# A change to a kernel

A Trainium2 kernel in Tile for eight cores. Each change is traced through the code before it is run; then its result is given, and at the end why.

## The inputs

From the reference program:

~~~python
kernel_name = 'mk_vit_tower_cls_d1_tok_img1024_r4_543267'
~~~

The reference program's inputs, by name, type and shape, before any split over the cores:

~~~text
x: bfloat16 [32, 3, 96, 96]
cls_tok: bfloat16 [1, 1, 256]
L0_tok_cls_token: bfloat16 [1, 1, 256]
L0_tok_cls_pos_embedding: bfloat16 [1, 1, 256]
L0_tok_ln1_g: bfloat16 [768]
L0_tok_ln1_b: bfloat16 [768]
L0_tok_W: bfloat16 [768, 256]
L0_tok_bias: bfloat16 [256]
L0_tok_ln2_g: bfloat16 [256]
L0_tok_ln2_b: bfloat16 [256]
L0_attn_W: bfloat16 [768, 256]
L0_attn_b: bfloat16 [768]
L0_ffn_centroids: bfloat16 [8, 256]
L0_ffn_ln_g: bfloat16 [8, 256]
L0_ffn_ln_b: bfloat16 [8, 256]
L0_ffn_w1: bfloat16 [8, 1024, 256]
L0_ffn_b1: bfloat16 [8, 1024]
L0_ffn_w2: bfloat16 [8, 256, 1024]
L0_ffn_b2: bfloat16 [8, 256]
~~~

## The kernel

This version passes the check below. Lines that stand in the diff are not repeated here, as marked.

~~~python
import numpy as np
import ml_dtypes
from concourse import mybir
import concourse.bass as bass
BF = mybir.dt.bfloat16
F32 = mybir.dt.float32
FR = mybir.dt.float32r
F16 = mybir.dt.float16
OP = mybir.AluOpType
ACTF = mybir.ActivationFunctionType
AX = mybir.AxisListType
G8 = [list(range(8))]
CORES = ("core_a", "core_b", "hbm")
EPS = 1e-5
CAP = 48
NB = CAP // 16
T = 38
def input_shard_spec():
    return {
        "x": (CORES, None, None, None),
        "L0_ffn_ln_g": (CORES, None),
        "L0_ffn_ln_b": (CORES, None),
        "L0_ffn_w1": (CORES, None, None),
        "L0_ffn_b1": (CORES, None),
        "L0_ffn_w2": (CORES, None, None),
        "L0_ffn_b2": (CORES, None),
# ... lines 27 to 38 stand in the diff
    valid = t_of < T
    for i in range(2):
        pe[64 * i + 2:64 * i + 38] = pe36
    nd = np.zeros((2, 128), np.float32)
    for b in range(2):
        nd[b] = valid & ((t_of >= 2) | ((b == 0) & (i_of == 0)))
    dup = lambda b, p: t_of[p] < 2 and not (b == 0 and i_of[p] == 0)
    L = np.zeros((3, 128, 128), np.float32)
    for li, (bs, bd) in enumerate(((0, 0), (0, 1), (1, 1))):
        for p in range(128):
            if not valid[p]:
                continue
            if dup(bd, p):
                if t_of[p] == 1 and bs == 0:
                    L[li, 0, p] = 1.0
                continue
            for q in range(128):
                if nd[bs, q] and (bs < bd or q < p):
                    L[li, q, p] = 1.0
# ... lines 58 to 68 stand in the diff
    patch = (t_of >= 2) & valid
    ind[0, 0:128] = patch
    ind[1, 128:256] = patch
# ... lines 72 to 83 stand in the diff
    ins = {k: v[(slice(None),) * len(v.shape)] for k, v in ins.items()}
    out = outs[0][:, :, :]
    cb_np, cf_np, io_np = _consts()
    cb_d = nc.inline_tensor(cb_np, name="cbf")
# ... lines 88 to 133 stand in the diff
        nc.sync.dma_start(out=io[:], in_=io_d[:, :])
# ... lines 135 to 202 stand in the diff
        WT = sb([128, 2, 768], BF, "WT")
        for c in range(2):
            wps = ps1([128, 768], BF, f"wps{c}")
# ... lines 206 to 224 stand in the diff
        cenc = sb([8, 256], F32, "cenc")
        V.tensor_scalar(cenc[:], cen[:], cenm[:], None, OP.subtract)
        cTp = ps1([128, 2, 8], F32, "cTp")
        for c in range(2):
# ... lines 229 to 415 stand in the diff
        for c in range(2):
            dp = ps1([128, 8 * CAP], F32, f"dp{c}")
            for b in range(2):
                PE.matmul(dp[:], lhsT=xn[b][:, c * 128:(c + 1) * 128], rhs=Pm[b][:], start=(b == 0), stop=(b == 1))
            dst = send[:, :, c * CAP:(c + 1) * CAP]
            src = dp[:].rearrange("p (e j) -> p e j", j=CAP)
            if c == 0:
                V.tensor_copy(dst, src)
            else:
                S.copy(dst, src)
        recv = sb([128, 8, FW], BF, "recv")
        with tc.collective(replica_groups=G8, shared_outs=[recv[:]], sems=1) as cc:
# ... lines 428 to 447 stand in the diff
            else:
                S.activation(hv, fp[:], ACTF.Relu, bias=fb1f[:, f:f + 1])
# ... lines 450 to 456 stand in the diff
                V.tensor_copy(ysend[:, k], yp[:])
            else:
                S.copy(ysend[:, k], yp[:])
        yr = sb([128, NB, 256], BF, "yr")
        with tc.collective(replica_groups=G8, shared_outs=[yr[:]], sems=1) as cc:
# ... lines 462 to 481 stand in the diff
~~~

## The check

Each version is built for the chip and then run in the instruction-level simulator with its race detector on. The run must end, and the outputs must be finite and agree with the reference within bounds. A version can fail by a data race, a semaphore race, a deadlock, NaN or inf, wrong values, a read of memory that it has not written, or a refusal by the build. The simulator fills memory that was never written with NaN and refuses most reads of bytes that still belong to an earlier tile. Tile gives a tile its slot at its first write; tiles of one tag take their slots in the order in which the code first writes them, while other ready work may be reordered; a deadlock over slots is found when the kernel is built.

## Change 1, to the kernel above

~~~diff
--- before.py
+++ after.py
@@ -27,12 +27,11 @@
     }
 def _consts():
     pos = np.arange(36)
-    wx, hy = pos // 6, pos % 6
+    hy, wx = pos // 6, pos % 6
     omega = (1.0 / np.float32(10000.0) ** (np.arange(64, dtype=np.float32) / np.float32(63))).astype(np.float32)
     xx = wx[:, None].astype(np.float32) * omega[None]
     yy = hy[:, None].astype(np.float32) * omega[None]
     pe36 = np.concatenate([np.sin(xx), np.cos(xx), np.sin(yy), np.cos(yy)], 1)
-    order = np.concatenate([[0, 1], 2 + hy * 6 + wx])
     pe = np.zeros((128, 256), np.float32)
     t_of = np.arange(128) % 64
     i_of = np.arange(128) // 64
@@ -58,11 +57,12 @@
     mask = np.zeros((128, T), np.float32)
     maskt = np.zeros((128, T), np.float32)
     delta = np.zeros((128, T), np.float32)
+    s_of = np.arange(T)
     for p in range(128):
         t = t_of[p]
         if t < T:
-            mask[p] = np.where(order[None, :] > order[t], -1e30, 0.0)
-            maskt[p] = np.where(order[t] > order[None, :], -1e30, 0.0)
+            mask[p] = np.where(s_of > t, -1e30, 0.0)
+            maskt[p] = np.where(t > s_of, -1e30, 0.0)
             delta[p, t] = 1.0
     bones = (i_of[:, None] == i_of[None, :]).astype(np.float32)
     ind = np.zeros((128, 256), np.float32)
@@ -72,12 +72,16 @@
     ind[2, 128:256] = t_of == 0
     ind[3, 128:256] = t_of == 1
     ind[4, 128:256] = t_of == 1
-    cb = np.concatenate([np.eye(128), L[0], L[1], L[2], bones, ind, mask, maskt, delta, nd[0][:, None], nd[1][:, None]], 1)
+    row0 = np.zeros((128, 256), np.float32)
+    row0[0, 0:128] = 1.0
+    row0[0, 128:256] = ~valid
+    e256 = np.tile(256.0 * np.arange(8), (128, 1))
+    cb = np.concatenate([np.eye(128), ind, row0, mask, maskt, delta, bones, L[0], L[1], L[2], nd[0][:, None], nd[1][:, None], e256], 1)
     kmask = np.zeros((128, 4), np.float32)
     for p in range(128):
         kmask[p, (p % 64) // 16] = 1.0
-    cf = np.concatenate([pe, kmask, nd.T, np.tile(8.0 - np.arange(8), (128, 1)), np.tile(CAP * np.arange(8.0), (128, 1)), np.eye(128)], 1)
-    io = np.tile(np.arange(8 * CAP), (128, 1))
+    cf = np.concatenate([pe, kmask, (nd.T - 1.0) * 1e4, np.tile(8.0 - np.arange(8), (128, 1)), np.eye(128)], 1)
+    io = np.tile((256 * np.arange(8)[:, None] + np.arange(CAP)[None]).reshape(-1), (128, 1))
     return cb.astype(ml_dtypes.bfloat16), cf.astype(np.float32), io.astype(np.float16)
 def kernel(tc, ins, outs):
     nc = tc.nc
@@ -88,46 +92,51 @@
     cf_d = nc.inline_tensor(cf_np, name="cf32")
     io_d = nc.inline_tensor(io_np, name="cio")
     V, S, P, PE = nc.vector, nc.scalar, nc.gpsimd, nc.tensor
-    with tc.sbuf_pool(name="sb", bufs=1) as pool, tc.psum_pool(name="ps", bufs=4) as pp:
+    with tc.sbuf_pool(name="sb", bufs=1) as pool, tc.psum_pool(name="ps", bufs=8) as pp:
         def sb(shape, dt, name):
             return pool.tile(shape, dt, name=name)
         def ps1(shape, dt, name):
             return pp.tile(shape, dt, name=name, tag="g")
-        def ps2(name):
-            return pp.tile([128, 2, 512], F32, name=name, tag="s2", bufs=2)
         xt = sb([72, 16, 96], BF, "xt")
         xw = sb([72, 6, 16, 16], BF, "xw")
         idb = sb([128, 128], BF, "idb")
         W = sb([128, 2, 3, 256], BF, "W")
         NCB = cb_np.shape[1]
-        cb = sb([128, NCB], BF, "cb")
+        cb = sb([128, NCB - 128], BF, "cb")
         cf = sb([128, cf_np.shape[1]], F32, "cf")
         io = sb([128, 8 * CAP], F16, "io")
         wq = sb([128, 6, 256], BF, "wq")
         w1 = sb([128, 8, 256], BF, "w1")
         w2 = sb([128, 2, 1024], BF, "w2")
-        g1 = sb([128, 2, 3], BF, "g1")
-        b1v = sb([128, 2, 3], BF, "b1v")
+        gb1 = sb([128, 2, 2, 3], BF, "gb1")
         vec5 = sb([5, 256], BF, "vec5")
-        rows = sb([1, 1280], BF, "rows")
+        rows = sb([128, 1280], BF, "rows")
         cen = sb([8, 256], BF, "cen")
         fgb = sb([128, 2, 2], BF, "fgb")
         fb1 = sb([128, 8], BF, "fb1")
+        zb = sb([128, 512], BF, "zb")
+        onesr = sb([128, 128], FR, "onesr")
+        xT = sb([128, 6, 4, 64], FR, "xT")
+        xsq = sb([128, 6, 4, 64], FR, "xsq")
+        gW = sb([128, 6, 258], FR, "gW")
+        V.memset(zb[:], 0.0)
+        V.memset(rows[:], 0.0)
+        S.dma_start(out=gb1[:, 0], in_=ins["L0_tok_ln1_g"].rearrange("(a q c) -> q a c", a=2, c=3))
         nc.sync.dma_start(out=xt[:], in_=ins["x"].rearrange("b c (h p) w -> (b c h) p w", p=16))
-        nc.scalar.dma_start(out=idb[:], in_=cb_d[:, 0:128])
+        nc.sync.dma_start(out=idb[:], in_=cb_d[:, 0:128])
         nc.sync.dma_start(out=W[:], in_=ins["L0_tok_W"].rearrange("(a q c) d -> q a c d", a=2, c=3))
-        nc.scalar.dma_start(out=g1[:], in_=ins["L0_tok_ln1_g"].rearrange("(a q c) -> q a c", a=2, c=3))
-        nc.scalar.dma_start(out=b1v[:], in_=ins["L0_tok_ln1_b"].rearrange("(a q c) -> q a c", a=2, c=3))
-        nc.sync.dma_start(out=cb[:], in_=cb_d[:, :])
+        S.dma_start(out=gb1[:, 1], in_=ins["L0_tok_ln1_b"].rearrange("(a q c) -> q a c", a=2, c=3))
+        S.preload_act_table_set("natural_log_exp_and_others")
+        nc.sync.dma_start(out=cb[:], in_=cb_d[:, 128:NCB])
+        nc.sync.dma_start(out=wq[:], in_=ins["L0_attn_W"].rearrange("(n p) c -> p n c", p=128))
         nc.sync.dma_start(out=cf[:], in_=cf_d[:, :])
-        nc.scalar.dma_start(out=rows[:, 0:256], in_=ins["L0_tok_bias"].unsqueeze(0))
-        nc.scalar.dma_start(out=vec5[0:1], in_=ins["L0_tok_ln2_g"].unsqueeze(0))
-        nc.scalar.dma_start(out=vec5[1:2], in_=ins["L0_tok_ln2_b"].unsqueeze(0))
-        nc.scalar.dma_start(out=vec5[2:3], in_=ins["cls_tok"][0])
-        nc.scalar.dma_start(out=vec5[3:4], in_=ins["L0_tok_cls_token"][0])
-        nc.scalar.dma_start(out=vec5[4:5], in_=ins["L0_tok_cls_pos_embedding"][0])
-        nc.sync.dma_start(out=wq[:], in_=ins["L0_attn_W"].rearrange("(n p) c -> p n c", p=128))
-        nc.sync.dma_start(out=rows[:, 256:1024], in_=ins["L0_attn_b"].unsqueeze(0))
+        P.dma_start(out=rows[0:1, 0:256], in_=ins["L0_tok_bias"].unsqueeze(0))
+        P.dma_start(out=vec5[0:1], in_=ins["L0_tok_ln2_g"].unsqueeze(0))
+        P.dma_start(out=vec5[1:2], in_=ins["L0_tok_ln2_b"].unsqueeze(0))
+        P.dma_start(out=vec5[2:3], in_=ins["cls_tok"][0])
+        P.dma_start(out=vec5[3:4], in_=ins["L0_tok_cls_token"][0])
+        P.dma_start(out=vec5[4:5], in_=ins["L0_tok_cls_pos_embedding"][0])
+        nc.sync.dma_start(out=rows[0:1, 256:1024], in_=ins["L0_attn_b"].unsqueeze(0))
         nc.sync.dma_start(out=cen[:], in_=ins["L0_ffn_centroids"])
         nc.sync.dma_start(out=w1[:], in_=ins["L0_ffn_w1"][0].rearrange("(n p) d -> p n d", p=128))
         nc.sync.dma_start(out=w2[:], in_=ins["L0_ffn_w2"][0].rearrange("(n p) f -> p n f", p=128))
@@ -135,68 +144,117 @@
         nc.sync.dma_start(out=fgb[:, 0, :], in_=ins["L0_ffn_ln_g"][0].rearrange("(n p) -> p n", p=128))
         nc.sync.dma_start(out=fgb[:, 1, :], in_=ins["L0_ffn_ln_b"][0].rearrange("(n p) -> p n", p=128))
         nc.sync.dma_start(out=fb1[:], in_=ins["L0_ffn_b1"][0].rearrange("(n p) -> p n", p=128))
-        nc.sync.dma_start(out=rows[:, 1024:1280], in_=ins["L0_ffn_b2"])
-        o = 128
-        Lm = [cb[:, o + 128 * k:o + 128 * (k + 1)] for k in range(3)]
-        o += 384
-        bones = cb[:, o:o + 128]; o += 128
-        ind = cb[0:5, o:o + 256]; o += 256
-        mask = cb[:, o:o + T]; o += T
-        maskt = cb[:, o:o + T]; o += T
-        delta = cb[:, o:o + T]; o += T
-        ndc = [cb[:, o:o + 1], cb[:, o + 1:o + 2]]
+        nc.sync.dma_start(out=rows[0:1, 1024:1280], in_=ins["L0_ffn_b2"])
+        o = 0
+        def cut(n):
+            nonlocal o
+            o += n
+            return cb[:, o - n:o]
+        ind = cut(256)[0:5]
+        e0 = cut(128)
+        inv0 = cut(128)
+        mask, maskt, delta = cut(T), cut(T), cut(T)
+        bones = cut(128)
+        Lm = [cut(128) for _ in range(3)]
+        ndc = [cut(1), cut(1)]
+        e256 = cut(8)
         pe = cf[:, 0:256]
         kmask = cf[:, 256:260]
-        ndf = cf[:, 260:262]
+        ndb = cf[:, 260:262]
         e8 = cf[:, 262:270]
-        ecap = cf[:, 270:278]
-        idf = cf[:, 278:406]
-        onesr = sb([128, 128], FR, "onesr")
-        P.memset(onesr[:].bitcast(F32), 1.0)
-        onesb = sb([1, 128], BF, "onesb")
-        P.memset(onesb[:], 1.0)
-        xT = sb([128, 6, 4, 64], FR, "xT")
-        xsq = sb([128, 6, 4, 64], FR, "xsq")
-        P.memset(xT[:].bitcast(F32), 0.0)
-        P.memset(xsq[:].bitcast(F32), 0.0)
-        gW = sb([128, 6, 258], FR, "gW")
-        P.memset(gW[:, :, 256:258].bitcast(F32), 1.0)
+        idf = cf[:, 270:398]
+        V.memset(xT[:].rearrange("p c b t -> p (c b) t")[:, :, 0:2].bitcast(F32), 0.0)
+        V.memset(xT[:].rearrange("p c b t -> p (c b) t")[:, :, 38:64].bitcast(F32), 0.0)
+        V.memset(xsq[:].rearrange("p c b t -> p (c b) t")[:, :, 0:2].bitcast(F32), 0.0)
+        V.memset(xsq[:].rearrange("p c b t -> p (c b) t")[:, :, 38:64].bitcast(F32), 0.0)
+        V.memset(onesr[:].bitcast(F32), 1.0)
+        V.memset(gW[:, :, 256:258].bitcast(F32), 1.0)
+        epst = sb([128, 2], F32, "epst")
+        V.memset(epst[:, 0:1], EPS)
+        V.memset(epst[:, 1:2], EPS * EPS)
         Vt = [sb([128, 16, 17], BF, f"Vt{b}") for b in range(2)]
-        att = [sb([128, 256], F32, f"att{b}") for b in range(2)]
+        pat = sb([128, 16, 17], BF, "pat")
+        P.memset(pat[:], 0.0)
+        P.memset(pat[0:1, :, 16:17], 1.0)
         for b in range(2):
             P.memset(Vt[b][:, :, 16:17], 1.0)
-            P.memset(att[b][:], 0.0)
+        def warm(n, name):
+            d = ps1([128, 512], F32, name)
+            for _ in range(n):
+                PE.matmul(d[:], lhsT=zb[:, 0:128], rhs=zb[:], start=True, stop=True)
+        warm(8, "warm0")
         xps = ps1([128, 6, 4, 36], BF, "xps")
         xtv = xt[:].rearrange("q p (w z) -> q w p z", w=6)
-        V.tensor_copy(xw[:, 0:4], xtv[:, 0:4])
-        S.copy(xw[:, 4:6], xtv[:, 4:6])
-        for w in range(6):
-            for a in range(2):
-                PE.transpose(xps[:, a * 3:a * 3 + 3, :, w * 6:w * 6 + 6].rearrange("p c b h -> p b c h"),
+        V.tensor_copy(xw[:, 0:3], xtv[:, 0:3])
+        V.tensor_copy(xw[:, 3:6], xtv[:, 3:6])
+        g1f = sb([128, 6], F32, "g1f")
+        Wv = W[:].rearrange("p a c d -> p (a c) d")
+        b1f = gb1[:, 1].rearrange("p a c -> p (a c)")
+        for a in range(2):
+            for w in range(6):
+                PE.transpose(xps[:, a * 3:a * 3 + 3, :, w::6].rearrange("p c b h -> p b c h"),
                              xw[:, w, a * 8:a * 8 + 8].rearrange("q p z -> q (p z)"), idb[0:72, 0:72])
+            if a == 0:
+                V.tensor_copy(g1f[:], gb1[:, 0].rearrange("p a c -> p (a c)"))
         for k in range(2):
             sl = slice(3 * k, 3 * k + 3)
             V.tensor_copy(xT[:, sl, :, 2:38], xps[:, sl])
+        for k in range(4):
+            S.activation(gW[:, k, 0:256], Wv[:, k], ACTF.Copy, scale=g1f[:, k:k + 1])
+        for k in range(4, 6):
+            V.tensor_scalar(gW[:, k, 0:256], Wv[:, k], g1f[:, k:k + 1], None, OP.mult)
+        for k in range(2):
+            sl = slice(3 * k, 3 * k + 3)
             S.activation(xsq[:, sl, :, 2:38], xps[:, sl], ACTF.Square)
-        g1f = sb([128, 6], F32, "g1f")
-        V.tensor_copy(g1f[:], g1[:].rearrange("p a c -> p (a c)"))
-        Wv = W[:].rearrange("p a c d -> p (a c) d")
-        for k in range(6):
-            V.tensor_scalar(gW[:, k, 0:256], Wv[:, k], g1f[:, k:k + 1], None, OP.mult)
-        csp = ps1([128, 2, 256], F32, "csp")
-        for k in range(6):
-            PE.matmul(csp[:, 0], lhsT=onesr[:], rhs=gW[:, k, 0:256], start=(k == 0), stop=(k == 5))
         csb = sb([128, 2, 256], F32, "csb")
         cbp = ps1([128, 256], F32, "cbp")
-        b1f = b1v[:].rearrange("p a c -> p (a c)")
         for k in range(6):
             PE.matmul(cbp[:], lhsT=b1f[:, k:k + 1].broadcast_to([128, 128]), rhs=Wv[:, k], start=(k == 0), stop=False)
-        PE.matmul(cbp[:], lhsT=onesb[:], rhs=rows[:, 0:256], start=False, stop=True)
-        S.copy(csb[:, 0], csp[:, 0])
+        PE.matmul(cbp[:], lhsT=e0, rhs=rows[:, 0:256], start=False, stop=True)
         S.copy(csb[:, 1], cbp[:])
+        csp = ps1([128, 256], F32, "csp")
+        for k in range(6):
+            PE.matmul(csp[:], lhsT=onesr[:], rhs=gW[:, k, 0:256], start=(k == 0), stop=(k == 5))
+        S.copy(csb[:, 0], csp[:])
+        def rsq(dst, var, eps=None, scale=1.0, bias=0.0):
+            S.activation(dst, var, ACTF.Ln, bias=epst[:, 0:1] if eps is None else eps, scale=scale)
+            S.activation(dst, dst, ACTF.Exp, scale=-0.5, bias=bias)
+        def ln_stats(z, name):
+            st = sb([128, 6], F32, name + "st")
+            V.bn_stats(st[:], z)
+            mv = sb([128, 2], F32, name + "mv")
+            V.bn_aggr(mv[:], st[:])
+            return mv
+        R2 = range(2)
+        yps, qps = [], []
+        for b in R2:
+            yp_ = ps1([128, 258], F32, f"yps{b}")
+            for k in range(6):
+                PE.matmul(yp_[:], lhsT=xT[:, k, 2 * b:2 * b + 2].rearrange("p i t -> p (i t)"), rhs=gW[:, k], start=(k == 0), stop=(k == 5))
+            qp_ = ps1([128, 2], F32, f"qps{b}")
+            for k in range(6):
+                PE.matmul(qp_[:], lhsT=xsq[:, k, 2 * b:2 * b + 2].rearrange("p i t -> p (i t)"), rhs=onesr[:, 0:2], start=(k == 0), stop=(k == 5))
+            yps.append(yp_)
+            qps.append(qp_)
         gbp = ps1([128, 2, 256], F32, "gbp")
         PE.matmul(gbp[:, 0], lhsT=ind[:, 0:128], rhs=vec5[:], start=True, stop=True)
         PE.matmul(gbp[:, 1], lhsT=ind[:, 128:256], rhs=vec5[:], start=True, stop=True)
+        z = []
+        for b in R2:
+            nm = sb([128, 1], F32, f"nm{b}")
+            V.tensor_scalar(nm[:], yps[b][:, 256:257], -1.0 / 768, None, OP.mult)
+            msq = sb([128, 1], F32, f"msq{b}")
+            V.tensor_tensor(msq[:], nm[:], nm[:], OP.mult)
+            var = sb([128, 1], F32, f"var{b}")
+            V.scalar_tensor_tensor(var[:], qps[b][:, 0:1], 1.0 / 768, msq[:], OP.mult, OP.subtract)
+            V.tensor_scalar(var[:], var[:], 0.0, None, OP.max)
+            r1 = sb([128, 1], F32, f"r1{b}")
+            rsq(r1[:], var[:])
+            u = sb([128, 256], F32, f"u{b}")
+            V.scalar_tensor_tensor(u[:], csb[:, 0], nm[:], yps[b][:, 0:256], OP.mult, OP.add)
+            zb_ = sb([128, 256], F32, f"z{b}")
+            V.scalar_tensor_tensor(zb_[:], u[:], r1[:], csb[:, 1], OP.mult, OP.add)
+            z.append(zb_)
         GB = sb([128, 2, 256], F32, "GB")
         S.copy(GB[:, 0], gbp[:, 0])
         V.tensor_tensor(GB[:, 1], gbp[:, 1], pe, OP.add)
@@ -206,19 +264,90 @@
             for n in range(6):
                 PE.transpose(wps[:, n * 128:(n + 1) * 128], wq[:, n, c * 128:(c + 1) * 128], idb[:])
             S.copy(WT[:, c], wps[:])
+        drep = sb([128, T, 16], BF, "drep")
+        P.tensor_copy(drep[:], delta.unsqueeze(2).broadcast_to([128, T, 16]))
+        h = []
+        for b in R2:
+            mv = ln_stats(z[b][:], f"l2{b}")
+            r2 = sb([128, 1], F32, f"r2{b}")
+            rsq(r2[:], mv[:, 1:2])
+            w = sb([128, 256], F32, f"w{b}")
+            V.scalar_tensor_tensor(w[:], z[b][:], mv[:, 0:1], GB[:, 0], OP.subtract, OP.mult)
+            hb = sb([128, 256], F32, f"h{b}")
+            V.scalar_tensor_tensor(hb[:], w[:], r2[:], GB[:, 1], OP.mult, OP.add)
+            h.append(hb)
+        xsT = []
+        for b in R2:
+            mv = ln_stats(h[b][:], f"la{b}")
+            ra = sb([128, 1], F32, f"ra{b}")
+            rsq(ra[:], mv[:, 1:2])
+            nra = sb([128, 1], F32, f"nra{b}")
+            V.scalar_tensor_tensor(nra[:], mv[:, 0:1], -1.0, ra[:], OP.mult, OP.mult)
+            xs0 = sb([128, 256], BF, f"xs0{b}")
+            S.activation(xs0[:], h[b][:], ACTF.Identity, scale=ra[:], bias=nra[:])
+            xp = ps1([128, 2, 128], BF, f"xp{b}")
+            for c in range(2):
+                PE.transpose(xp[:, c], xs0[:, c * 128:(c + 1) * 128], idb[:])
+            xsT_ = sb([128, 2, 128], BF, f"xsT{b}")
+            V.tensor_copy(xsT_[:], xp[:])
+            xsT.append(xsT_)
+        q, km = [], []
+        for b in R2:
+            kp = ps1([128, 2, 128], F32, f"kp{b}")
+            qp = ps1([128, 2, 128], F32, f"qp{b}")
+            for n in (2, 3, 0, 1):
+                dst = (qp if n < 2 else kp)[:, n % 2]
+                for c in range(2):
+                    PE.matmul(dst, lhsT=WT[:, c, n * 128:(n + 1) * 128], rhs=xsT[b][:, c], start=(c == 0), stop=False)
+                PE.matmul(dst, lhsT=rows[:, 256 + n * 128:256 + (n + 1) * 128], rhs=e0, start=False, stop=True)
+            q_ = sb([128, 2, 128], BF, f"q{b}")
+            km_ = sb([128, 4, 2, 128], BF, f"km{b}")
+            S.activation(km_[:, 0], kp[:], ACTF.Copy, scale=kmask[:, 0:1])
+            V.tensor_scalar(km_[:, 2], kp[:], kmask[:, 2:3], None, OP.mult)
+            S.activation(km_[:, 1], kp[:], ACTF.Copy, scale=kmask[:, 1:2])
+            V.tensor_scalar(km_[:, 3], kp[:], kmask[:, 3:4], None, OP.mult)
+            S.copy(q_[:], qp[:])
+            vp = ps1([128, 256], F32, f"vp{b}")
+            for c in range(2):
+                PE.matmul(vp[:], lhsT=xsT[b][:, c], rhs=WT[:, c, 512:768], start=(c == 0), stop=False)
+            PE.matmul(vp[:], lhsT=e0, rhs=rows[:, 768:1024], start=False, stop=True)
+            S.copy(Vt[b][:, :, 0:16], vp[:].rearrange("p (h d) -> p h d", d=16))
+            q.append(q_)
+            km.append(km_)
+        mrep = mask.unsqueeze(1).broadcast_to([128, 8, T])
+        mtrep = maskt.unsqueeze(1).broadcast_to([128, 8, T])
+        PT = [[None, None], [None, None]]
+        for b in R2:
+            for r in range(2):
+                rs = slice(64 * r, 64 * r + 64)
+                sps = ps1([128, 304], F32, f"sps{b}{r}")
+                PE.matmul(sps[:], lhsT=idb[:], rhs=mrep, start=True, stop=False, skip_group_check=True)
+                for hf in range(2):
+                    for i in range(2):
+                        os_ = slice(64 * i, 64 * i + 64)
+                        PE.matmul(sps[os_, hf * 152:hf * 152 + 152], lhsT=q[b][rs, hf, os_], rhs=km[b][rs, :, hf, 64 * i:64 * i + T],
+                                  start=False, stop=(hf == 1), skip_group_check=True)
+                negm = sb([128, 8], BF, f"negm{b}{r}")
+                V.tensor_reduce(negm[:], sps[:].rearrange("p (a s) -> p a s", s=T), AX.X, OP.max, negate=True)
+                stp = ps1([128, 304], F32, f"stp{b}{r}")
+                PE.matmul(stp[:], lhsT=idb[:], rhs=mtrep, start=True, stop=False, skip_group_check=True)
+                for hf in range(2):
+                    for i in range(2):
+                        os_ = slice(64 * i, 64 * i + 64)
+                        for v in range(4):
+                            PE.matmul(stp[os_, hf * 152 + v * T:hf * 152 + (v + 1) * T], lhsT=km[b][rs, v, hf, os_], rhs=q[b][rs, hf, 64 * i:64 * i + T],
+                                      start=False, stop=False, skip_group_check=True)
+                D = sb([128, T, 8], BF, f"D{b}{r}")
+                V.tensor_tensor(D[:], drep[:, :, 0:8], negm[:].unsqueeze(1).broadcast_to([128, T, 8]), OP.mult)
+                PE.matmul(stp[:], lhsT=bones, rhs=D[:].rearrange("p t a -> p a t"), start=False, stop=True, skip_group_check=True)
+                PT_ = sb([128, 8, T], BF, f"PT{b}{r}")
+                S.activation(PT_[:].rearrange("p a t -> p (a t)"), stp[:], ACTF.Exp, scale=0.25)
+                PT[b][r] = PT_
+        fgf = sb([128, 2, 2], F32, "fgf")
+        P.tensor_copy(fgf[:], fgb[:])
+        w1u = sb([128, 2, 1024], BF, "w1u")
         w1T = sb([128, 2, 1024], BF, "w1T")
-        for c in range(2):
-            wp1 = ps1([128, 1024], BF, f"w1p{c}")
-            for n in range(8):
-                PE.transpose(wp1[:, n * 128:(n + 1) * 128], w1[:, n, c * 128:(c + 1) * 128], idb[:])
-            S.copy(w1T[:, c], wp1[:])
         w2T = sb([128, 8, 256], BF, "w2T")
-        for h in range(2):
-            wp2 = ps1([128, 4, 256], BF, f"w2p{h}")
-            for n in range(4):
-                for c in range(2):
-                    PE.transpose(wp2[:, n, c * 128:(c + 1) * 128], w2[:, c, (h * 4 + n) * 128:(h * 4 + n + 1) * 128], idb[:])
-            S.copy(w2T[:, h * 4:h * 4 + 4], wp2[:])
         cenm = sb([8, 1], F32, "cenm")
         V.tensor_reduce(cenm[:], cen[:], AX.X, OP.add)
         V.tensor_scalar(cenm[:], cenm[:], 1.0 / 256, None, OP.mult)
@@ -229,187 +358,71 @@
             PE.transpose(cTp[:, c], cenc[:, c * 128:(c + 1) * 128], idf[0:8, 0:8])
         cT = sb([128, 2, 8], F32, "cT")
         V.tensor_copy(cT[:], cTp[:])
-        fgf = sb([128, 2, 2], F32, "fgf")
-        V.tensor_copy(fgf[:], fgb[:])
-        fb1f = sb([128, 8], F32, "fb1f")
-        V.tensor_copy(fb1f[:], fb1[:])
-        epst = sb([128, 1], F32, "epst")
-        P.memset(epst[:], EPS)
-        S.preload_act_table_set("natural_log_exp_and_others")
-        def rsq(dst, var):
-            S.activation(dst, var, ACTF.Ln, bias=epst[:])
-            S.activation(dst, dst, ACTF.Exp, scale=-0.5)
-        def rstd_of(var, name, mulv=None):
-            r = sb([128, 1], F32, name)
-            rsq(r[:], var)
-            return r
-        def ln_stats(z, name):
-            st = sb([128, 6], F32, name + "st")
-            V.bn_stats(st[:], z)
-            mv = sb([128, 2], F32, name + "mv")
-            V.bn_aggr(mv[:], st[:])
-            return mv
-        h = []
-        rawp = None
-        raws = sb([128, 2, 8], F32, "raws")
-        rstd3 = sb([128, 2], F32, "rstd3")
-        xn, base = [], []
-        for b in range(2):
-            yps = ps1([128, 258], F32, f"yps{b}")
-            qps = ps1([128, 2], F32, f"qps{b}")
-            for k in range(6):
-                PE.matmul(yps[:], lhsT=xT[:, k, 2 * b:2 * b + 2].rearrange("p i t -> p (i t)"), rhs=gW[:, k], start=(k == 0), stop=(k == 5))
-            for k in range(6):
-                PE.matmul(qps[:], lhsT=xsq[:, k, 2 * b:2 * b + 2].rearrange("p i t -> p (i t)"), rhs=onesr[:, 0:2], start=(k == 0), stop=(k == 5))
-            nm = sb([128, 1], F32, f"nm{b}")
-            V.tensor_scalar(nm[:], yps[:, 256:257], -1.0 / 768, None, OP.mult)
-            msq = sb([128, 1], F32, f"msq{b}")
-            V.tensor_tensor(msq[:], nm[:], nm[:], OP.mult)
-            var = sb([128, 1], F32, f"var{b}")
-            V.scalar_tensor_tensor(var[:], qps[:, 0:1], 1.0 / 768, msq[:], OP.mult, OP.subtract)
-            V.tensor_scalar(var[:], var[:], 0.0, None, OP.max)
-            r1 = rstd_of(var[:], f"r1{b}")
-            u = sb([128, 256], F32, f"u{b}")
-            V.scalar_tensor_tensor(u[:], csb[:, 0], nm[:], yps[:, 0:256], OP.mult, OP.add)
-            z = sb([128, 256], F32, f"z{b}")
-            V.scalar_tensor_tensor(z[:], u[:], r1[:], csb[:, 1], OP.mult, OP.add)
-            mv = ln_stats(z[:], f"l2{b}")
-            r2 = rstd_of(mv[:, 1:2], f"r2{b}")
-            w = sb([128, 256], F32, f"w{b}")
-            V.scalar_tensor_tensor(w[:], z[:], mv[:, 0:1], GB[:, 0], OP.subtract, OP.mult)
-            hb = sb([128, 256], F32, f"h{b}")
-            V.scalar_tensor_tensor(hb[:], w[:], r2[:], GB[:, 1], OP.mult, OP.add)
-            h.append(hb)
-            mv = ln_stats(hb[:], f"la{b}")
-            ra = rstd_of(mv[:, 1:2], f"ra{b}")
-            xs0 = sb([128, 256], BF, f"xs0{b}")
-            V.tensor_scalar(xs0[:], hb[:], mv[:, 0:1], ra[:], OP.subtract, OP.mult)
-            xp = ps1([128, 2, 128], BF, f"xp{b}")
-            for c in range(2):
-                PE.transpose(xp[:, c], xs0[:, c * 128:(c + 1) * 128], idb[:])
-            xsT = sb([128, 2, 128], BF, f"xsT{b}")
-            V.tensor_copy(xsT[:], xp[:])
-            qk = ps1([128, 4, 128], F32, f"qk{b}")
-            for n in range(4):
-                for c in range(2):
-                    PE.matmul(qk[:, n], lhsT=WT[:, c, n * 128:(n + 1) * 128], rhs=xsT[:, c], start=(c == 0), stop=False)
-                PE.matmul(qk[:, n], lhsT=rows[:, 256 + n * 128:256 + (n + 1) * 128], rhs=onesb[:], start=False, stop=True)
-            q = sb([128, 2, 128], BF, f"q{b}")
-            S.copy(q[:], qk[:, 0:2])
-            k_ = sb([128, 2, 128], BF, f"k{b}")
-            V.tensor_copy(k_[:], qk[:, 2:4])
-            km = sb([128, 4, 2, 128], BF, f"km{b}")
-            for v in range(4):
-                V.tensor_scalar(km[:, v], k_[:], kmask[:, v:v + 1], None, OP.mult)
-            vp = ps1([128, 256], F32, f"vp{b}")
-            for c in range(2):
-                PE.matmul(vp[:], lhsT=xsT[:, c], rhs=WT[:, c, 512:768], start=(c == 0), stop=False)
-            PE.matmul(vp[:], lhsT=onesb[:], rhs=rows[:, 768:1024], start=False, stop=True)
-            S.copy(Vt[b][:, :, 0:16], vp[:].rearrange("p (h d) -> p h d", d=16))
-            sps = ps2(f"sps{b}")
-            stp = ps2(f"stp{b}")
-            mrep = mask.unsqueeze(1).broadcast_to([128, 8, T])
-            mtrep = maskt.unsqueeze(1).broadcast_to([128, 8, T])
+        h1 = []
+        for b in R2:
+            op = ps1([128, 272], F32, f"op{b}")
+            PE.matmul(op[:], lhsT=inv0, rhs=pat[:].rearrange("p h d -> p (h d)"), start=True, stop=False, skip_group_check=True)
             for r in range(2):
-                PE.matmul(sps[:, r, 0:304], lhsT=idb[:], rhs=mrep, start=True, stop=False, skip_group_check=True)
-                PE.matmul(stp[:, r, 0:304], lhsT=idb[:], rhs=mtrep, start=True, stop=False, skip_group_check=True)
-            for r in range(2):
-                rs = slice(64 * r, 64 * r + 64)
-                for hf in range(2):
-                    for i in range(2):
-                        os_ = slice(64 * i, 64 * i + 64)
-                        PE.matmul(sps[os_, r, hf * 152:hf * 152 + 152], lhsT=q[rs, hf, os_], rhs=km[rs, :, hf, 64 * i:64 * i + T],
-                                  start=False, stop=(hf == 1), skip_group_check=True)
-                        for v in range(4):
-                            PE.matmul(stp[os_, r, hf * 152 + v * T:hf * 152 + (v + 1) * T], lhsT=km[rs, v, hf, os_], rhs=q[rs, hf, 64 * i:64 * i + T],
-                                      start=False, stop=False, skip_group_check=True)
-            negm = sb([128, 16], BF, f"negm{b}")
-            V.tensor_reduce(negm[:].rearrange("p (r a) -> p r a", r=2), sps[:, :, 0:304].rearrange("p r (a s) -> p r a s", s=T), AX.X, OP.max, negate=True)
-            D = sb([128, 16, T], BF, f"D{b}")
-            V.tensor_tensor(D[:], delta.unsqueeze(1).broadcast_to([128, 16, T]), negm[:].unsqueeze(2).broadcast_to([128, 16, T]), OP.mult)
-            for r in range(2):
-                PE.matmul(stp[:, r, 0:304], lhsT=bones, rhs=D[:, r * 8:r * 8 + 8], start=False, stop=True, skip_group_check=True)
-            PT = sb([128, 16, T], BF, f"PT{b}")
-            S.activation(PT[:].rearrange("p (r a) t -> p r (a t)", r=2), stp[:, :, 0:304], ACTF.Exp, scale=0.25)
-            op = ps2(f"op{b}")
-            for i in range(2):
-                ks = slice(64 * i, 64 * i + T)
-                for hh in range(16):
-                    r, rem = divmod(hh, 8)
-                    hf, v = divmod(rem, 4)
-                    hd = hf * 8 + r * 4 + v
-                    PE.matmul(op[ks, i, hd * 17:hd * 17 + 17], lhsT=PT[ks, hh], rhs=Vt[b][ks, hd], start=True, stop=True)
-                oi = op[ks, i, 0:272].rearrange("p (h d) -> p h d", d=17)
-                rc = sb([128, 16], F32, f"rc{b}{i}")
-                V.reciprocal(rc[ks], oi[:, :, 16])
-                V.tensor_tensor(att[b][ks].rearrange("p (h d) -> p h d", d=16), oi[:, :, 0:16], rc[ks].unsqueeze(2).broadcast_to([T, 16, 16]), OP.mult)
-            h1 = sb([128, 256], F32, f"h1{b}")
-            V.tensor_tensor(h1[:], hb[:], att[b][:], OP.add)
+                for i in range(2):
+                    ks = slice(64 * i, 64 * i + T)
+                    for rem in range(8):
+                        hf, v = divmod(rem, 4)
+                        hd = hf * 8 + r * 4 + v
+                        PE.matmul(op[ks, hd * 17:hd * 17 + 17], lhsT=PT[b][r][ks, rem], rhs=Vt[b][ks, hd], start=False, stop=True, skip_group_check=True)
+            oi = op[:].rearrange("p (h d) -> p h d", d=17)
+            rc = sb([128, 16], F32, f"rc{b}")
+            V.reciprocal(rc[:], oi[:, :, 16])
+            att = sb([128, 256], F32, f"att{b}")
+            V.tensor_tensor(att[:].rearrange("p (h d) -> p h d", d=16), oi[:, :, 0:16], rc[:].unsqueeze(2).broadcast_to([128, 16, 16]), OP.mult)
+            h1_ = sb([128, 256], F32, f"h1{b}")
+            V.tensor_tensor(h1_[:], h[b][:], att[:], OP.add)
+            h1.append(h1_)
+        xn, base, oh, Pm, mvs, mxs, slots = [], [], [], [], [], [], []
+        mx = sb([128, 2], F32, "mx")
+        lv = sb([128, 2, 2], F32, "lv")
+        s2 = sb([128, 2], F32, "s2")
+        slot = sb([128, 2], F32, "slot")
+        for b in R2:
             hp = ps1([128, 2, 128], F32, f"hp{b}")
             for c in range(2):
-                PE.transpose(hp[:, c], h1[:, c * 128:(c + 1) * 128], idf)
+                PE.transpose(hp[:, c], h1[b][:, c * 128:(c + 1) * 128], idf)
             hT = sb([128, 2, 128], F32, f"hT{b}")
             S.copy(hT[:], hp[:])
             rawp = ps1([128, 8], F32, f"rawp{b}")
             for c in range(2):
                 PE.matmul(rawp[:], lhsT=hT[:, c], rhs=cT[:, c], start=(c == 0), stop=(c == 1))
-            V.tensor_copy(raws[:, b], rawp[:])
-            mv = ln_stats(h1[:], f"lf{b}")
-            rsq(rstd3[:, b:b + 1], mv[:, 1:2])
-            xs = sb([128, 256], F32, f"xs{b}")
-            V.tensor_scalar(xs[:], h1[:], mv[:, 0:1], rstd3[:, b:b + 1], OP.subtract, OP.mult)
-            vv = sb([128, 1], F32, f"vv{b}")
-            V.tensor_tensor(vv[:], rstd3[:, b:b + 1], rstd3[:, b:b + 1], OP.mult)
-            V.tensor_tensor(vv[:], vv[:], mv[:, 1:2], OP.mult)
-            rx = rstd_of(vv[:], f"rx{b}")
-            xnb = sb([128, 256], BF, f"xn{b}")
-            V.tensor_scalar(xnb[:], xs[:], rx[:], ndf[:, b:b + 1], OP.mult, OP.mult)
-            xn.append(xnb)
-            bs = sb([128, 256], F32, f"base{b}")
-            P.tensor_tensor(bs[:], h1[:], xs[:], OP.add)
-            base.append(bs)
-        B8 = [128, 2, 8]
-        mx = sb([128, 2], F32, "mx")
-        V.tensor_reduce(mx[:], raws[:], AX.X, OP.max)
-        ge = sb(B8, F32, "ge")
-        V.tensor_tensor(ge[:], raws[:], mx[:].unsqueeze(2).broadcast_to(B8), OP.is_ge)
-        V.tensor_tensor(ge[:], ge[:], e8.unsqueeze(1).broadcast_to(B8), OP.mult)
-        m2 = sb([128, 2], F32, "m2")
-        V.tensor_reduce(m2[:], ge[:], AX.X, OP.max)
-        oh = sb(B8, BF, "oh")
-        V.tensor_tensor(oh[:], ge[:], m2[:].unsqueeze(2).broadcast_to(B8), OP.is_equal)
-        alpha = sb([128, 2], F32, "alpha")
-        V.tensor_tensor(alpha[:], mx[:], rstd3[:], OP.mult)
-        V.tensor_scalar(alpha[:], alpha[:], -80.0, None, OP.max)
-        S.activation(alpha[:], alpha[:], ACTF.Exp, scale=-1.0)
-        V.tensor_scalar(alpha[:], alpha[:], 1.0, None, OP.add)
-        V.reciprocal(alpha[:], alpha[:])
-        posp = ps1([128, 3, 8], F32, "posp")
-        PE.matmul(posp[:, 0], lhsT=Lm[0], rhs=oh[:, 0], start=True, stop=True)
-        PE.matmul(posp[:, 1], lhsT=Lm[1], rhs=oh[:, 0], start=True, stop=False)
-        PE.matmul(posp[:, 1], lhsT=Lm[2], rhs=oh[:, 1], start=False, stop=True)
-        PE.matmul(posp[:, 2], lhsT=ndc[0].broadcast_to([128, 128]), rhs=oh[:, 0], start=True, stop=False)
-        PE.matmul(posp[:, 2], lhsT=ndc[1].broadcast_to([128, 128]), rhs=oh[:, 1], start=False, stop=True)
-        t1 = sb(B8, F32, "t1")
-        V.tensor_tensor(t1[:], oh[:], posp[:, 0:2], OP.mult)
-        pa = sb([128, 2], F32, "pa")
-        V.tensor_reduce(pa[:], t1[:], AX.X, OP.add)
-        t2 = sb(B8, F32, "t2")
-        V.tensor_tensor(t2[:], oh[:], ecap.unsqueeze(1).broadcast_to(B8), OP.mult)
-        pb = sb([128, 2], F32, "pb")
-        V.tensor_reduce(pb[:], t2[:], AX.X, OP.add)
-        V.tensor_tensor(pb[:], pb[:], pa[:], OP.add)
-        ov = sb([128, 2], F32, "ov")
-        V.tensor_scalar(ov[:], pa[:], float(CAP), 10000.0, OP.is_ge, OP.mult)
-        slot = sb([128, 2], F32, "slot")
-        V.tensor_tensor(slot[:], pb[:], ov[:], OP.add)
-        cmx = sb([128, 1], F32, "cmx")
-        V.tensor_reduce(cmx[:], posp[:, 2], AX.X, OP.max)
-        Pm = []
-        for b in range(2):
+            st = sb([128, 6], F32, f"lfst{b}")
+            V.bn_stats(st[:], h1[b][:])
+            V.bn_aggr(lv[:, b], st[:])
+            V.tensor_reduce(mx[:, b:b + 1], rawp[:], AX.X, OP.max)
+            ge = sb([128, 8], F32, f"ge{b}")
+            V.scalar_tensor_tensor(ge[:], rawp[:], mx[:, b:b + 1], e8, OP.is_ge, OP.mult)
+            m2 = sb([128, 1], F32, f"m2{b}")
+            V.tensor_reduce(m2[:], ge[:], AX.X, OP.max)
+            oh_ = sb([128, 8], BF, f"oh{b}")
+            V.tensor_scalar(oh_[:], ge[:], m2[:], None, OP.is_equal)
+            oh.append(oh_)
+            posp = ps1([128, 8], F32, f"posp{b}")
+            PE.matmul(posp[:], lhsT=idb[:], rhs=e256, start=True, stop=False)
+            if b == 1:
+                PE.matmul(posp[:], lhsT=Lm[1], rhs=oh[0][:], start=False, stop=False)
+            PE.matmul(posp[:], lhsT=Lm[2 * b], rhs=oh_[:], start=False, stop=True)
+            t1 = sb([128, 8], F32, f"t1{b}")
+            V.tensor_tensor_reduce(out=t1[:], in0=oh_[:], in1=posp[:], scale=1.0, scalar=0.0, op0=OP.mult, op1=OP.add, accum_out=slot[:, b:b + 1])
             pm = sb([128, 8 * CAP], BF, f"Pm{b}")
             V.tensor_scalar(pm[:], io[:], slot[:, b:b + 1], None, OP.is_equal)
             Pm.append(pm)
+            rsq(s2[:, b:b + 1], lv[:, b, 1:2], eps=epst[:, 1:2], scale=1.0 + EPS, bias=ndb[:, b:b + 1])
+            ns2 = sb([128, 1], F32, f"ns2{b}")
+            V.scalar_tensor_tensor(ns2[:], lv[:, b, 0:1], -1.0, s2[:, b:b + 1], OP.mult, OP.mult)
+            xnb = sb([128, 256], BF, f"xn{b}")
+            S.activation(xnb[:], h1[b][:], ACTF.Identity, scale=s2[:, b:b + 1], bias=ns2[:])
+            xn.append(xnb)
+        cntp = ps1([128, 8], F32, "cntp")
+        PE.matmul(cntp[:], lhsT=ndc[0].broadcast_to([128, 128]), rhs=oh[0][:], start=True, stop=False)
+        PE.matmul(cntp[:], lhsT=ndc[1].broadcast_to([128, 128]), rhs=oh[1][:], start=False, stop=True)
+        cmx = sb([128, 1], F32, "cmx")
+        V.tensor_reduce(cmx[:], cntp[:], AX.X, OP.max)
         FW = 2 * CAP + 2
         send = sb([128, 8, FW], BF, "send")
         V.tensor_copy(send[:, :, 2 * CAP:FW].rearrange("p s f -> p s f"), cmx[:].unsqueeze(2).broadcast_to([128, 8, 2]))
@@ -428,20 +441,50 @@
             (rsem,) = cc.sems
             n = cc.remote_dma_broadcast_einops(recv[:], send[:], remote_sem=rsem, rearrange="R p S f -> S p R f")
             cc.wait_inc(rsem, n, acquire=[recv[:]])
+        for c in range(2):
+            wp1 = ps1([128, 1024], BF, f"w1p{c}")
+            for n in range(8):
+                PE.transpose(wp1[:, n * 128:(n + 1) * 128], w1[:, n, c * 128:(c + 1) * 128], idb[:])
+            S.copy(w1u[:, c], wp1[:])
+            P.tensor_scalar(w1T[:, c], w1u[:, c], fgf[:, 0, c:c + 1], None, OP.mult)
+        for hh in range(2):
+            wp2 = ps1([128, 4, 256], BF, f"w2p{hh}")
+            for n in range(4):
+                for c in range(2):
+                    PE.transpose(wp2[:, n, c * 128:(c + 1) * 128], w2[:, c, (hh * 4 + n) * 128:(hh * 4 + n + 1) * 128], idb[:])
+            S.copy(w2T[:, hh * 4:hh * 4 + 4], wp2[:])
+        b1p = ps1([128, 8], F32, "b1p")
+        for f in range(8):
+            for c in range(2):
+                PE.matmul(b1p[:, f:f + 1], lhsT=w1u[:, c, f * 128:(f + 1) * 128], rhs=fgb[:, 1, c:c + 1], start=(c == 0), stop=(c == 1))
+        fb1f = sb([128, 8], F32, "fb1f")
+        V.tensor_tensor(fb1f[:], b1p[:], fb1[:], OP.add)
+        r3 = sb([128, 2], F32, "r3")
+        rsq(r3[:], lv[:, :, 1])
+        alpha = sb([128, 2], F32, "alpha")
+        V.tensor_tensor(alpha[:], mx[:], r3[:], OP.mult)
+        V.tensor_scalar(alpha[:], alpha[:], -80.0, None, OP.max)
+        S.activation(alpha[:], alpha[:], ACTF.Exp, scale=-1.0)
+        V.tensor_scalar(alpha[:], alpha[:], 1.0, None, OP.add)
+        V.reciprocal(alpha[:], alpha[:])
+        nr3 = sb([128, 2], F32, "nr3")
+        V.scalar_tensor_tensor(nr3[:], lv[:, :, 0], -1.0, r3[:], OP.mult, OP.mult)
+        V.tensor_scalar(r3[:], r3[:], 1.0, None, OP.add)
+        for b in R2:
+            bs = sb([128, 256], F32, f"base{b}")
+            S.activation(bs[:], h1[b][:], ACTF.Identity, scale=r3[:, b:b + 1], bias=nr3[:, b:b + 1])
+            base.append(bs)
         ptp = ps1([128, 2, NB, 128], BF, "ptp")
         for b in range(2):
             for k in range(NB):
                 PE.transpose(ptp[:, b, k], Pm[b][:].rearrange("p (q k) -> p k q", k=NB)[:, k], idb[:])
         PmT = sb([128, 2, NB, 128], BF, "PmT")
         S.copy(PmT[:], ptp[:])
-        hn = sb([128, 2, 8, CAP], BF, "hn")
-        for c in range(2):
-            V.tensor_scalar(hn[:, c], recv[:, :, c * CAP:(c + 1) * CAP], fgf[:, 0, c:c + 1], fgf[:, 1, c:c + 1], OP.mult, OP.add)
         hid = sb([128, 8, 8, CAP], BF, "hid")
         for f in range(8):
             fp = ps1([128, 8 * CAP], F32, f"fp{f}")
             for c in range(2):
-                PE.matmul(fp[:], lhsT=w1T[:, c, f * 128:(f + 1) * 128], rhs=hn[:, c], start=(c == 0), stop=(c == 1))
+                PE.matmul(fp[:], lhsT=w1T[:, c, f * 128:(f + 1) * 128], rhs=recv[:, :, c * CAP:(c + 1) * CAP], start=(c == 0), stop=(c == 1))
             hv = hid[:, f].rearrange("p r j -> p (r j)")
             if f % 2 == 0:
                 V.tensor_scalar(hv, fp[:], fb1f[:, f:f + 1], 0.0, OP.add, OP.max)
@@ -450,7 +493,7 @@
         ysend = sb([128, NB, 256], BF, "ysend")
         for k in range(NB):
             yp = ps1([128, 256], F32, f"yp{k}")
-            PE.matmul(yp[:], lhsT=onesb[:], rhs=rows[:, 1024:1280], start=True, stop=False)
+            PE.matmul(yp[:], lhsT=e0, rhs=rows[:, 1024:1280], start=True, stop=False)
             for f in range(8):
                 PE.matmul(yp[:], lhsT=hid[:, f].rearrange("p r j -> p (r j)").rearrange("p (q k) -> p k q", k=NB)[:, k], rhs=w2T[:, f], start=False, stop=(f == 7))
             if k % 2 == 0:
@@ -462,20 +505,17 @@
             (rsem,) = cc.sems
             n = cc.remote_dma_broadcast_einops(yr[:], ysend[:], remote_sem=rsem, rearrange="R (S a) k d -> S (R a) k d")
             cc.wait_inc(rsem, n, acquire=[yr[:]])
-        mine = sb([128, 2, 256], BF, "mine")
+        ov_ = out.rearrange("(r b i) t d -> b i t r d", i=2, b=2)
         for b in range(2):
             fo = ps1([128, 256], F32, f"fo{b}")
             for k in range(NB):
                 PE.matmul(fo[:], lhsT=PmT[:, b, k], rhs=yr[:, k], start=(k == 0), stop=(k == NB - 1))
-            V.scalar_tensor_tensor(mine[:, b], fo[:], alpha[:, b:b + 1], base[b][:], OP.mult, OP.add)
-        fin = sb([128, 8, 2, 256], BF, "fin")
-        with tc.collective(replica_groups=G8, shared_outs=[fin[:]], sems=1) as cc:
-            (rsem,) = cc.sems
-            n = cc.remote_dma_broadcast_einops(fin[:].rearrange("p r b d -> p r (b d)"), mine[:].rearrange("p b d -> p (b d)"), remote_sem=rsem, repeat="R p f -> S p R f")
-            cc.wait_inc(rsem, n, acquire=[fin[:]])
-        fv = fin[:].rearrange("p r b d -> p (r b) d")
-        ov_ = out.rearrange("(n i) t d -> i t n d", i=2)
-        for i in range(2):
-            nc.sync.dma_start(out=ov_[i, 0:2], in_=fv[64 * i:64 * i + 2])
-            for w in range(6):
-                nc.sync.dma_start(out=ov_[i, 2:38].rearrange("(h w) n d -> w h n d", w=6)[w], in_=fv[64 * i + 2 + w * 6:64 * i + 8 + w * 6])
+            mine = sb([128, 256], BF, f"mine{b}")
+            V.scalar_tensor_tensor(mine[:], fo[:], alpha[:, b:b + 1], base[b][:], OP.mult, OP.add)
+            fin = sb([128, 8, 256], BF, f"fin{b}")
+            with tc.collective(replica_groups=G8, shared_outs=[fin[:]], sems=1) as cc:
+                (rsem,) = cc.sems
+                n = cc.remote_dma_broadcast_einops(fin[:], mine[:], remote_sem=rsem, repeat="R p f -> S p R f")
+                cc.wait_inc(rsem, n, acquire=[fin[:]])
+            for i in range(2):
+                nc.sync.dma_start(out=ov_[b, i], in_=fin[64 * i:64 * i + T])
~~~

### Trace

1. Hunks in order.
 - `_consts`: patch order (`hy, wx`), masks from `s_of`, new `row0`/`e256`, new column order of `cb`, `ndb`-style columns in `cf`, `io` with stride 256.
 - Pools: one PSUM tag "g" with `bufs=8`; `ps2` and tag "s2" removed. Tiles `gb1`, `rows` [128,1280], `zb`, `pat`.
 - Loads moved between queues; `cb` without its first 128 columns.
 - `cut` slicing; partial memsets of `xT`/`xsq`; warm matmuls; transposes into `w::6`.
 - LN, QKV and attention split into loops over `R2`; tiles `sps{b}{r}`, `stp{b}{r}`, `op{b}`.
 - Routing per `b`, LN affine folded into `w1T`/`fb1f`, base via ScalarE, late weight transposes.
 - `fin` split into two collectives, whole-row output DMAs.

2. Constants. `cb` is eye 128, ind 256, row0 256, three of 38, bones 128, L 384, nd 2, e256 8. The cuts take ind 256, e0 128, inv0 128, T three times, bones 128, three of 128, two of 1, then 8, starting after the skipped eye. The orders agree. `cf`: 256 + 4 + 2 + 8 = 270, and `idf = cf[:, 270:398]`. `nonlocal o` binds to `o = 0` in `kernel`. Values in `e256` reach 1792, a multiple of 256 with three significant bits, exact in bf16; `io` reaches 1839, below 2048, exact in fp16.

3. PSUM space and slots. Per partition: `xps` 6·4·36·2 = 1728 B, `wp1` 2048, `wp2` 2048, `ptp` 1536, `dp` 1536, `sps` 1216, `op` 1088, `warm0` 2048. Each fits one bank, and eight slots fill the eight banks. Slot order starts warm0, xps, cbp, csp, yps0, qps0, yps1, qps1; gbp is ninth and takes the slot of warm0, which has no reader. wps0 needs a second of these slots freed, such as that of xps, whose readers (`xT`, `xsq` copies) precede it. `kp` is written before `qp` because n runs 2, 3, 0, 1, and is declared first. `sps`/`stp` pairs are consumed by their own `negm`, `D` and `Exp`. Later, hp0, rawp0, posp0, hp1, rawp1, posp1, cntp, dp0, dp1: every tile's readers depend only on earlier tiles. No slot cycle.

4. Bias rows. `V.memset(rows[:], 0.0)` precedes the DMAs into `rows[0:1, ...]`. `e0` has ones only in row 0, so `lhsT=e0, rhs=rows[:, 0:256]` adds row 0 to all 128 outputs. With operands swapped, for q and k, it adds the bias per output partition. K=128 on both sides; partitions 1–127 hold zeros, not NaN.

5. `xT`/`xsq` coverage. Columns 0:2 and 38:64 are memset and 2:38 written from `xps`. All 64 are covered. `gW` 0:256 gets k=0..3 from ScalarE and 4..5 from VectorE, 256:258 from memset.

6. Transpose output `xps[:, a*3:a*3+3, :, w::6]`, two-byte elements. Input rows q = (b c h), 72 of them; output dims b=4, c=3, h=6, with h stepping 6 elements. For w=0 the indices are 0, 6, …, 30; for w=1, 1, 7, …; for w=5, 5, 11, …, 35. Taken by access pattern, 0..35 are each written once, index h·6+w, which matches the new `hy, wx`. Question: does a two-byte transpose honour that step? The Trainium skill's PSUM page says a 1- or 2-byte transpose writes two slots as one word, and a stepped output lands elsewhere; the old `w*6:w*6+6` was unit-step with even runs. On the chip, w=0 would put h=1 at index 1, and indices 6..11 would never be written. The check is the simulator, and nothing printed says that it reproduces this pairing or that the build refuses it. The suspicion stays open: a real hardware hazard, with an unknown result in this check.

7. Attention numbers. `sps{b}{r}` starts with `idb` × `mrep` over 304 columns with start=True, and later matmuls add. One r, hence one row half, per tile. `D[p,t,a]` = delta·negm, and `bones` sums within one image; read as "p t a -> p a t" it gives the order (a, t) of `stp`. Column hf·152+v·38 is a = hf·4+v, the `rem` used for `PT[b][r][ks, rem]`. Consistent.

8. `op` now holds both i in one bank, where i had its own bank before. `inv0` × `pat` with start=True writes all 272 columns on 128 partitions: zero on valid rows, and 1 at column 16 of each head on invalid rows. Then `op[ks, ...]`, start=False, adds once per head, so valid rows get the product and invalid ones divide 0 by 1. Is there a collision? i=0 reads rows 0–37 and writes partitions 0–37; i=1 reads 64–101 and writes 64–101. Those are different row tiles in one bank but different quadrants. AWS's wording forbids row tiles sharing a bank; the Trainium skill's PSUM page measures collisions per bank × quadrant, with different quadrants clean between engines. The two write sets are disjoint in partitions. A bank-wide rule in the detector would flag it; possible, not established.

9. Finite rows. Invalid partitions have xT=0, `yps`=0, var 0, so Ln sees EPS. `s2` has bias (nd−1)·1e4: exp of about −1e4 is 0 for rows outside nd, so `ns2`=0 and `xn`=0. Their `slot` equals 256·e, which hits slot 0 of an expert, but they contribute zero to `dp`.

10. Routing algebra. `posp` starts at 256·e, adds Lm[0]·oh0 for b=0, Lm[1]·oh0 + Lm[2]·oh1 for b=1. At most 145 counted tokens, below 256, so positions ≥ 48 match no `io` entry and the removed `ov` is not needed. Double LN: 1/sqrt(var(1+EPS)+EPS²) equals the product of the two former factors. `alpha` and `nr3` read `r3` before it becomes r3+1; `base` = h1(1+r3) − mean·r3 = h1 + xs.

11. FFN fold. `w1T` is `w1u` scaled per partition by `fgf[:, 0, c:c+1]`; `b1p` adds w1·beta; `fb1f` adds `fb1`. Columns of `b1p` are finished groups before the next start, so clearing bits loses nothing.

12. Operand legality. GpSimd's compute touches only SBUF (among others `drep`, `fgf`, `w1T`, `pat`). Each VectorE two-input operation has at most one PSUM input, for example (`oh_`, `posp`), (`b1p`, `fb1`), (`qps`, `msq`), (`csb`, `yps`). All PSUM element writes by matmul are fp32, or bf16 for transposes. Shared `kp` readers on S and V get ordering from Tile.

13. Output. `fin{b}` and its semaphore are separate per b, and each wait acquires its own tile. `ov_[b, i]` is [38, 8, 256], as is `fin[64 * i:64 * i + T]`. Image r·4+b·2+i agrees with the old (r b) then i.

14. Weighing. Index algebra, coverage, slots and finiteness close. The open risks are the stepped bf16 transpose (unwritten reads or wrong values if modelled) and the two row tiles in `op`. The riskiest access is `w::6`; by its access pattern it covers every element that the `xT` copy reads. The forecast is a pass, with moderate confidence.

Verdict before the run: it passes the check (chance of passing: 68 in 100).

### Result

The version deadlocked.

~~~text
concourse.bass_interp.DeadlockException: Deadlock detected!
Tile w1_316 (needed by I-317, InstTensorScalarPtr from kernel.py::275) is waiting for a slot of tag 'w1' (without tag= or offset=, a tile's tag is its name) of pool 'sb' (bufs=1); all of that tag's slots are held by w1_108.
If the tiles on a line above must be live at the same time, raise bufs= for their tag or give some of them another tag.
Core 0, ins I-319, InstTensorScalarPtr from kernel.py::277 deadlocked waiting for instruction I-317, InstTensorScalarPtr from kernel.py::275 to complete in instruction I-319
Core 0, ins I-337, InstBNStats from kernel.py::224 deadlocked waiting for instruction I-319, InstTensorScalarPtr from kernel.py::277 to complete in instruction I-337
Core 0, ins I-339, InstBNStatsAggregate from kernel.py::226 deadlocked waiting for instruction I-337, InstBNStats from kernel.py::224 to complete in instruction I-339
Core 0, ins I-341, InstActivation from kernel.py::220 deadlocked waiting for instruction I-339, InstBNStatsAggregate from kernel.py::226 to complete in instruction I-341
Core 0, ins I-342, InstActivation from kernel.py::221 deadlocked waiting for instruction I-341, InstActivation from kernel.py::220 to complete in instruction I-342
Core 0, ins I-344, InstTensorScalarPtr from kernel.py::285 deadlocked waiting for instruction I-342, InstActivation from kernel.py::221 to complete in instruction I-344
Core 0, ins I-344, InstTensorScalarPtr from kernel.py::285 deadlocked waiting for instruction I-339, InstBNStatsAggregate from kernel.py::226 to complete in instruction I-344
Core 0, ins I-346, InstActivation from kernel.py::287 deadlocked waiting for instruction I-344, InstTensorScalarPtr from kernel.py::285 to complete in instruction I-346
Core 0, ins I-346, InstActivation from kernel.py::287 deadlocked waiting for instruction I-342, InstActivation from kernel.py::221 to complete in instruction I-346
Core 0, ins I-346, InstActivation from kernels/tile_own
~~~

## Trying a fix

In pool `sb` (bufs=1) a tile's name is its tag. `w = sb([128, 256], F32, f"w{b}")` is named `w1` at b=1, as is the weight tile `w1 = sb([128, 8, 256], BF, "w1")`. So w1_316, written by I-317, waits for w1_108, whose last readers are the `wp1` transposes. Change 1 moved these behind the first collective. In PSUM tag `g`, `w1p0` is first written after `xp1`, which needs `h[1]`, hence this `w`: a cycle. I-319 is `hb`; I-337 to I-346 run from its statistics to `xs0`, where the message is cut. A repair needs separate tags. Renaming the temporary keeps the late transposes; more bufs would needlessly add a slot of the weight tile's size. No other printed `sb` name repeats while its predecessor is needed.

~~~diff
--- before.py
+++ after.py
@@ -272,5 +272,5 @@
             r2 = sb([128, 1], F32, f"r2{b}")
             rsq(r2[:], mv[:, 1:2])
-            w = sb([128, 256], F32, f"w{b}")
+            w = sb([128, 256], F32, f"wln{b}")
             V.scalar_tensor_tensor(w[:], z[b][:], mv[:, 0:1], GB[:, 0], OP.subtract, OP.mult)
             hb = sb([128, 256], F32, f"h{b}")
~~~

With `wln0` and `wln1`, the layer-norm temporary waits for no weight reader, so `h[1]` and the later transposes can proceed. The added tag costs 1024 bytes per partition; the printed tiles total roughly 120 KiB, well inside about 208 KiB. The deadlock may have hidden a numerical fault or race: the stepped bf16 transposes into `w::6` and the two row tiles sharing `op` remain the main risks. The name fault itself is clear, so a pass is likelier than not. Chance of passing: 80 in 100.

The patched version stopped with an error in the simulator.

~~~text
concourse.bass_interp.WorkerFailure: Worker process crashed during simulation: 1 (exit code 1), 2 (exit code 1), 3 (exit code 1), 4 (exit code 1), 5 (exit code 1), 6 (exit code 1), 7 (exit code 1), 8 (exit code 1)
Worker 1 raised ValueError: I-176: a transpose of bfloat16 elements into xps_172 with access pattern [[864, 128], [36, 4], [144, 3], [6, 6]] ([step in elements, count], the partitions first). The tensor engine writes 2-byte slots (a 1-byte element takes a whole slot) two at a time, as one aligned 4-byte word, so some of these elements would land at other addresses than the pattern gives. Use one run of adjacent slots, or runs of an even number of adjacent slots that each start on a 4-byte boundary.
(The other workers' errors are in this exception's `raised`, and on stderr.)
~~~

### A second try, on top of the first

The first cause held: the `w1` name cycle is gone. Another fault that it hid now shows, the one suspected in step 6. I-176 transposes bf16 into xps_172 with innermost step 6, from `w::6` in the changed transpose. Per instruction, [36, 4], [144, 3] and [6, 6] are b, c and h. Slots are written in pairs as one aligned word, so the second of a pair, meant for six elements on, lands beside the first. A repair that keeps the two-byte transposes and the new `_consts` needs adjacent even runs but still `h*6+w` order in `xT`. `w*6:w*6+6` gives runs of six starting at byte 12w. The permutation then moves to the readers, `tensor_copy` and `Square`, where PSUM reads may stride and element size is respected. The other printed bf16 transposes write runs of 128.

~~~diff
--- before.py
+++ after.py
@@ -193,5 +193,5 @@
         for a in range(2):
             for w in range(6):
-                PE.transpose(xps[:, a * 3:a * 3 + 3, :, w::6].rearrange("p c b h -> p b c h"),
+                PE.transpose(xps[:, a * 3:a * 3 + 3, :, w * 6:w * 6 + 6].rearrange("p c b h -> p b c h"),
                              xw[:, w, a * 8:a * 8 + 8].rearrange("q p z -> q (p z)"), idb[0:72, 0:72])
             if a == 0:
@@ -199,5 +199,6 @@
         for k in range(2):
             sl = slice(3 * k, 3 * k + 3)
-            V.tensor_copy(xT[:, sl, :, 2:38], xps[:, sl])
+            V.tensor_copy(xT[:, sl].rearrange("p c b t -> p (c b) t")[:, :, 2:38].rearrange("p n (h w) -> p n h w", w=6),
+                          xps[:, sl].rearrange("p c b t -> p (c b) t").rearrange("p n (w h) -> p n h w", h=6))
         for k in range(4):
             S.activation(gW[:, k, 0:256], Wv[:, k], ACTF.Copy, scale=g1f[:, k:k + 1])
@@ -206,5 +207,6 @@
         for k in range(2):
             sl = slice(3 * k, 3 * k + 3)
-            S.activation(xsq[:, sl, :, 2:38], xps[:, sl], ACTF.Square)
+            S.activation(xsq[:, sl].rearrange("p c b t -> p (c b) t")[:, :, 2:38].rearrange("p n (h w) -> p n h w", w=6),
+                         xps[:, sl].rearrange("p c b t -> p (c b) t").rearrange("p n (w h) -> p n h w", h=6), ACTF.Square)
         csb = sb([128, 2, 256], F32, "csb")
         cbp = ps1([128, 256], F32, "cbp")
~~~

The transposes now use the form that passed before change 1. Both readers map `w*6+h` to `2+h*6+w`, covering all 36 patch columns. Merging c and b leaves the partition plus three dimensions on each side, with 12·6·6 elements per copy. No tile grows. Risk remains in what ran only after I-176: the two row tiles in `op`, the new routing and layer-norm folding, and races around the collectives. Their algebra closes in the trace, so a pass is likely. Chance of passing: 80 in 100.

The patched version passed the check.

The run confirms that both faults are gone. The patched version was not run on a chip. Each hunk mends the fault itself and adds no order. The rename was not run to its end without the transpose edit, but the second message shows the slot cycle gone. Given up is the direct write in `h*6+w` order. `xT` and `xsq` now read PSUM with a step, and the late weight transposes stay. No other printed line had to change for the check. Separate tags were not the only repair of the first fault: more bufs for tag `w1`, which the message also names, would add one slot of 4096 bytes per partition, against 1024 for the rename.

## Why change 1 failed

The deciding rule, that a tile without tag= or offset= has its name as tag, comes from the first message. Before the change the same two names stood, but the transposes that read the weights preceded the loop that writes `w`, so the slot could be released.

The second fault's rule, that 2-byte transposes fill aligned words in pairs, is also the Trainium skill's in its PSUM page. Unit-step runs of six protected the old lines.

On a chip. The build stops while the instructions are being ordered, so no program exists and nothing reaches a chip.

The trace in hindsight. No step compared SBUF names. Step 1 listed tiles without `f"w{b}"`, and step 3 ended with "No slot cycle" after ordering only PSUM tag "g". It was assumed that every `sb` tile has its own slot; step 14's "slots ... close" repeated the omission.

Step 6 found the second fault and left open whether the check would show it. The second run settles that: the simulator refuses the stepped two-byte transpose. Step 14 then weighed coverage by the access pattern, which this write does not follow.

Step 10's 145 holds only as the most tokens counted ahead of one token: `nd` marks 74 rows for b=0 and 72 for b=1, 146 in all, so the highest position is 145, below 256. In step 9 not every row outside nd has slot 256·e: a duplicate row with t=1 gets 256·e+1 if row 0 chose the same expert. Its `xn` is zero either way.

Step 8's two row tiles in one bank remain in the patched version, which passed the check with them; no chip run settles them.

To carry over. When a change moves a tile's last read later, expand the formatted tile names and tags, and where a tag has more tiles than slots, look for another tile of that tag whose first write now comes before that read and on which the read depends. When it gives a two-byte transpose an output that is stepped, or whose runs are odd or start off a 4-byte boundary, check where the paired slots land before counting coverage.
